# A change to a kernel

A Trainium2 kernel in raw Bass. Each change is traced through the code before it is run; then its result is given, and at the end why.

## The inputs

The reference program's inputs, by name, type and shape:

~~~text
x: float32 [32, 128, 128]
ctx_1024: float32 [32, 128, 128]
mask_BxS2_bf1: bool [32, 128]
g_xattn: float32 [2]
g_ffn: float32 [2]
L0_xattn_wq: float32 [128, 128]
L0_xattn_bq: float32 [128]
L0_xattn_wk: float32 [128, 128]
L0_xattn_bk: float32 [128]
L0_xattn_wv: float32 [128, 128]
L0_xattn_bv: float32 [128]
L0_xattn_wo: float32 [128, 128]
L0_xattn_bo: float32 [128]
L0_ffn_gate_w: float32 [128, 8]
L0_ffn_gate_b: float32 [8]
L0_ffn_w1: float32 [8, 128, 512]
L0_ffn_b1: float32 [8, 512]
L0_ffn_w2: float32 [8, 512, 128]
L0_ffn_b2: float32 [8, 128]
L1_xattn_Wq: float32 [128, 128]
L1_xattn_bq: float32 [128]
L1_xattn_Wk: float32 [128, 128]
L1_xattn_bk: float32 [128]
L1_xattn_Wv: float32 [128, 128]
L1_xattn_bv: float32 [128]
L1_xattn_Wo: float32 [128, 128]
L1_xattn_bo: float32 [128]
L1_ffn_W1: float32 [8, 128, 512]
L1_ffn_b1: float32 [8, 512]
L1_ffn_W2: float32 [8, 512, 128]
L1_ffn_b2: float32 [8, 128]
L1_ffn_Wr: float32 [128, 8]
L1_ffn_br: float32 [8]
~~~

## The kernel

This version passes the check below. Parts that the changes do not touch are left out, as marked.

~~~python
import numpy as np
from contextlib import ExitStack
import concourse.bass as bass
from concourse import mybir
from concourse.alu_op_type import AluOpType as ALU
class Tile:
    def __init__(self, layer, lap, v):
        self.layer, self.lap, self.v = layer, lap, v
    def at(self, k):
        v = self.v + k
        return Tile(self.layer, self.lap + v // 4, v % 4)
    @property
    def i(self):
        return self.lap * 4 + self.v
    @property
    def u(self):
        return self.v % 2
    def count(self, n_tiles):
        return self.lap * 4 + (self.v + n_tiles * self.layer)
    def laps2(self, n_tiles):
        return self.lap * 2 + (self.v // 2 + self.layer * len(range(self.u, n_tiles, 2)))
    def laps4(self, n_tiles):
        return self.lap + self.layer * len(range(self.v, n_tiles, 4))
class Group:
    def __init__(self, layer, turn, ring):
        self.layer, self.turn, self.ring = layer, turn, ring
    def at(self, k):
        r = self.ring + k
        return Group(self.layer, self.turn + r // 3, r % 3)
    @property
    def g(self):
        return self.turn * 3 + self.ring
    def count(self, n_groups):
        return self.turn * 3 + (self.ring + n_groups * self.layer)
    def laps(self, n_groups):
        return self.turn + self.layer * len(range(self.ring, n_groups, 3))
def wait(eng, sem, value):
    if isinstance(value, int) and value <= 0:
        return
    eng.wait_ge(sem, value)
def alone(eng, sem, value):
    wait(eng, sem, value)
    if not isinstance(value, int):
        eng.nop(nofuse=True)
def flamingo_kernel(nc, x, ctx_1024, mask_BxS2_bf1, g_xattn, g_ffn,
# ... lines 46 to 49 left out
    f32, bf16, u8 = mybir.dt.float32, mybir.dt.bfloat16, mybir.dt.uint8
    i32, u32 = mybir.dt.int32, mybir.dt.uint32
    ACT = mybir.ActivationFunctionType
    AX = mybir.AxisListType.X
    NB, S, DM = x.shape
    H, DK = 16, 8
    GB = 2
    NG = NB // GB
    W = GB * S
    NP = H // 2
    PRODUCTS = [(0, 0), (0, 1), (0, 2), (1, 0), (1, 1), (2, 0)]
    NPR = len(PRODUCTS)
    RUNS = [(0, 3), (3, 2), (5, 1)]
    RP = 2 * NPR * DK
    RS = RP + 3
    RT = RS + 6
    E, F = L0_ffn_w1.shape[0], L0_ffn_w1.shape[2]
    FC = F // 128
    T = 128
    NT = NB * S // T + E - 1
    EPS = 1e-5
    SCALE = float(np.float32(1.0) / np.sqrt(np.float32(DK)))
    FILL = 1e8
# ... lines 73 to 76 left out
    with stack:
        def sb(name, shape, dt=f32):
            return stack.enter_context(nc.sbuf_tensor(name, shape, dt))
        def sem(name):
            return stack.enter_context(nc.semaphore(name))
        def row(ap):
            return ap.rearrange("(a n) -> a n", a=1)
        x_sb = sb("x_sb", [128, NB, DM])
        wT = sb("wT", [128, 8, DM])
        bnat = sb("bnat", [4, DM])
        bperm = sb("bperm", [4, DM])
        bcol = sb("bcol", [128, 4])
        bvr = sb("bvr", [128, 2, DM])
        bor = sb("bor", [128, 2, DM])
        gr = sb("gr", [128, 4])
        tg = sb("tg", [128, 4])
        gw = sb("gw", [128, 2, E])
        gb = sb("gb", [128, 2, E])
        ident = sb("ident", [128, 128])
        identb = sb("identb", [128, 128], bf16)
        half = sb("half", [128, 2])
        ones_m = sb("ones_m", [128, 4, 32])
        maskrep = sb("maskrep", [128, NB * S], u8)
        mask8 = sb("mask8", [NB, S], u8)
        mval = sb("mval", [NB, S])
        mparts = sb("mparts", [NB, 3, S], bf16)
        mres = sb("mres", [NB, S])
        B1, B2, W2 = F, F + FC, F + FC + DM
        EW = W2 + FC * DM
        ex = sb("ex", [128, E, EW])
        b1T = sb("b1T", [128, 2, E * FC])
        b1n = sb("b1n", [E * FC, 2, 128])
        tri = sb("tri", [128, 128])
        ones = sb("ones", [128, 256])
        e_row = sb("e_row", [128, NB, E])
        t_row = sb("t_row", [1, NT, E])
        e_int, t_int = sb("e_int", [128, NB, E], i32), sb("t_int", [1, NT, E], i32)
        top, gsum, gate = sb("top", [128, NB]), sb("gsum", [128, NB]), sb("gate", [128, NB])
        below, expd = sb("below", [128, NB, E]), sb("expd", [128, NB, E])
        notop, first, chosen = sb("notop", [128, NB, E]), sb("first", [128, NB]), sb("chosen", [128, NB, E], bf16)
        tot, cum, pos = sb("tot", [128, E, NB]), sb("cum", [128, E, NB]), sb("pos", [128, E, NB])
        cnt, cumn, tiles, cumt, off = (sb(n, [128, E]) for n in ("cnt", "cumn", "tiles", "cumt", "off"))
        cnt_i = sb("cnt_i", [128, 2, E], i32)
        slot_f, slot_i = sb("slot_f", [128, NB]), sb("slot_i", [128, NB], i32)
        within_i, tile_i = sb("within_i", [128, NB], i32), sb("tile_i", [128, NB], i32)
        within, tile = sb("within", [128, NB], bf16), sb("tile", [128, NB], bf16)
        count_i, count_f = sb("count_i", [128, 128], i32), sb("count_f", [128, 128])
        q1_i, q1 = sb("q1_i", [128, 1], i32), sb("q1", [128, 1])
        spare_i, spare = sb("spare_i", [128, NT], i32), sb("spare", [128, NT])
        at_slot = sb("at_slot", [128, NB, T], bf16)
        wnat = at_slot[:, :, :].rearrange("q b t -> q (b t)")[:, 0:2 * 8 * DM].bitcast(f32).rearrange(
            "p (m n) -> p m n", m=8)
        at_tile = sb("at_tile", [128, NB, NT], bf16)
        token_parts = sb("token_parts", [128, NB, 2, NT], bf16)
        count_b = sb("count_b", [128, 128], bf16)
        tri_b, ones_b = sb("tri_b", [128, 128], bf16), sb("ones_b", [128, 128], bf16)
        row1, id1, empty = sb("row1", [128, NT]), sb("id1", [128, NT]), sb("empty", [128, NT])
        idx = sb("idx", [128, NT, 2], u32)
        past, texp_f, texp = sb("past", [1, NT, E]), sb("texp_f", [1, NT]), sb("texp", [1, NT], i32)
        XR = 4
        stg = [sb(f"stg{v}", [128, EW]) for v in range(XR)]
        xs = [sb(f"xs{v}", [128, DM]) for v in range(XR)]
        xsT = [sb(f"xsT{u}", [128, T]) for u in range(2)]
        hT = [sb(f"hT{u}", [128, FC, T]) for u in range(2)]
        ys = [sb(f"ys{u}", [128, DM]) for u in range(2)]
        yg = [sb(f"yg{j}", [128, GB, DM]) for j in range(3)]
        ixr = [sb(f"ixr{v}", [128, 1], u32) for v in range(XR)]
        ixw = [sb(f"ixw{u}", [128, 1], u32) for u in range(2)]
        Qst = [sb(f"Qst{j}", [128, NP, 2, GB, S], bf16) for j in range(3)]
        Kst = [sb(f"Kst{j}", [128, NP, GB, S], bf16) for j in range(3)]
        Vm = [sb(f"Vm{j}", [128, GB, 4, 128]) for j in range(3)]
        cg = [sb(f"cg{j}", [128, GB, DM]) for j in range(3)]
        cgT = [sb(f"cgT{j}", [128, W]) for j in range(3)]
        xn = sb("xn", [128, GB, DM])
        xn2g = sb("xn2g", [128, GB, DM])
        xT = sb("xT", [128, W])
        Qf, Kf = sb("Qf", [128, W]), sb("Kf", [128, W])
        qres, kres = sb("qres", [128, W]), sb("kres", [128, W])
        qp, kp = sb("qp", [128, 3, W], bf16), sb("kp", [128, 3, W], bf16)
        P = sb("P", [128, 4, 512])
        negm = sb("negm", [128, GB, 2, NP])
        nres = sb("nres", [128, GB, 2, NP])
        negp = sb("negp", [128, GB, 2, 3, NP], bf16)
        mT = sb("mT", [48, GB, 128], bf16)
        R = sb("R", [128, GB, 128])
        cT = sb("cT", [128, GB, 128])
        st1, st2 = sb("st1", [128, GB, 6]), sb("st2", [128, GB, 6])
        mv1, mv2 = sb("mv1", [128, GB, 2]), sb("mv2", [128, GB, 2])
        ve1, ve2 = sb("ve1", [128, GB]), sb("ve2", [128, GB])
        rs1, rs2 = sb("rs1", [128, GB]), sb("rs2", [128, GB])
        x2T = sb("x2T", [128, W])
        logits = sb("logits", [128, NB, E])
        SB = [stack.enter_context(nc.psum_tensor(f"SB{i}", [128, 512], f32)) for i in range(2)]
        ST = [stack.enter_context(nc.psum_tensor(f"ST{i}", [128, 512], f32)) for i in range(2)]
        PV = [stack.enter_context(nc.psum_tensor(f"PV{i}", [128, 512], f32)) for i in range(2)]
        M = [stack.enter_context(nc.psum_tensor(f"M{i}", [128, 512], f32)) for i in range(2)]
        q_dram = nc.dram_tensor("q_parts", [3, 3, 2 * DK, NP * 2 * W], bf16, kind="Internal").ap()
        k_dram = nc.dram_tensor("k_parts", [3, 3, 2 * DK, NP * W], bf16, kind="Internal").ap()
        m_dram = nc.dram_tensor("mask_parts", [3, NB * S], bf16, kind="Internal").ap()
        xn2_dram = nc.dram_tensor("tokens_normed", [NB * S, DM], f32, kind="Internal").ap()
        y_dram = nc.dram_tensor("expert_outputs", [NB * S + NT * T, DM], f32, kind="Internal").ap()
        s_ex, s_b1l, s_b1t, s_b1s = (sem(n) for n in ("experts_loaded", "b1_loaded", "b1_transposed", "b1_stored"))
        s_ri, s_rt = sem("route_constants"), sem("route_steps")
        s_rx, s_rc, s_slot = sem("route_exp"), sem("route_counts"), sem("slots_ready")
        s_oh, s_id1, s_inv, s_tok = sem("slot_one_hot"), sem("slots_tokens_summed"), sem("token_steps"), sem("slots_tokens")
        s_ixr, s_ixw = sem("read_index_copied"), sem("write_index_copied")
        s_sg = sem("stage_filled")
        s_xl = [sem(f"tile_loaded{v}") for v in range(XR)]
        s_ysw = [sem(f"tile_written{u}") for u in range(2)]
        s_ft, s_fte, s_f1, s_fg, s_f2, s_fy = (sem(n) for n in (
            "tile_transposed", "tileT_stored", "hidden_done", "hidden_gelu", "expert_done", "expert_stored"))
        s_yg, s_xu = [sem(f"expert_rows_loaded{j}") for j in range(3)], sem("x_updated")
        s_w, s_x, s_b, s_mk = sem("w_loaded"), sem("x_loaded"), sem("small_loaded"), sem("mask_loaded")
        s_c = [sem(f"ctx_loaded{j}") for j in range(3)]
        s_bk = sem("bias_columns_loaded")
        s_id, s_cst, s_set = sem("ident_steps"), sem("constants_ready"), sem("setup_steps")
        s_tg, s_wtp, s_wte, s_wo_s = sem("tanh_ready"), sem("w_transposed"), sem("w_stored"), sem("out_w_scaled")
        s_mst, s_mpw = sem("mask_steps"), sem("mask_parts_written")
        s_st1, s_pw1, s_xn = sem("norm1_stats"), sem("norm1_rstd"), sem("xn_ready")
        s_v1, s_v2, s_ag1, s_ag2 = sem("norm1_eps"), sem("norm2_eps"), sem("norm1_bn"), sem("norm2_bn")
        s_xT, s_xTe = sem("xT_done"), sem("xT_stored")
        s_cTp, s_cTe = sem("ctxT_done"), sem("ctxT_stored")
        s_q, s_qf, s_k, s_kf, s_v, s_vm = (sem(n) for n in ("q_done", "q_stored", "k_done", "k_stored", "v_done", "v_stored"))
        s_qs, s_ks = sem("q_split"), sem("k_split")
        s_qi, s_ki, s_ni = sem("q_split_steps"), sem("k_split_steps"), sem("max_split_steps")
        s_sl, s_gt, s_rk = sem("slot_steps"), sem("gate_steps"), sem("route_rows")
        s_qt, s_kt = sem("q_rest"), sem("k_rest")
        s_qw, s_kw = [sem(f"q_parts_in_dram{j}") for j in range(3)], [sem(f"k_parts_in_dram{j}") for j in range(3)]
        s_qr, s_kr = [sem(f"q_stack_loaded{j}") for j in range(3)], [sem(f"k_stack_loaded{j}") for j in range(3)]
        s_s, s_max = sem("scores_done"), sem("max_done")
        s_ns, s_mTp, s_mTe = sem("max_split"), sem("max_transposed"), sem("max_stored")
        s_md = [sem(f"max_rows_loaded{b}") for b in range(GB)]
        s_st, s_exp, s_pv = sem("shifted_scores_done"), sem("exp_done"), sem("pv_done")
        s_rec, s_nrm, s_wo, s_xa = sem("recip_done"), sem("ctx_normed"), sem("out_proj_done"), sem("x_added")
        s_xb = sem("out_bias_added")
        s_st2, s_pw2, s_xn2 = sem("norm2_stats"), sem("norm2_rstd"), sem("xn2_ready")
        s_dz, s_bT, s_bp, s_bc = (sem(n) for n in ("dram_zeroed", "bias_transposed", "bias_permuted", "bias_columns"))
        s_qz, s_kz, s_rows = sem("q_stack_zero"), sem("stack_ends_set"), sem("standing_rows_set")
        s_x2k = sem("xn2_kept")
        s_x2T, s_x2Te, s_lg, s_lga = sem("xn2T_done"), sem("xn2T_stored"), sem("logits_done"), sem("logits_stored")
        s_out = sem("out_written")
        expert_ins = [(L0_ffn_w1, L0_ffn_b1, L0_ffn_w2, L0_ffn_b2), (L1_ffn_W1, L1_ffn_b1, L1_ffn_W2, L1_ffn_b2)]
        NEX = 2 * FC + 1
        EX_STEPS = list(range(-1, 2)) + list(range(NG - 5, NG + 1))
        assert len(EX_STEPS) == NEX
        TWO_ONES = float(np.array([0x3F803F80], np.uint32).view(np.float32)[0])
        NXD = 4
        def span(gr_):
            return bass.ds(gr_.g * GB, GB) if not isinstance(gr_.g, int) else slice(gr_.g * GB, gr_.g * GB + GB)
        def tokens(gr_):
            n = GB * S
            return bass.ds(gr_.g * n, n) if not isinstance(gr_.g, int) else slice(gr_.g * n, gr_.g * n + n)
        def one(index):
            return bass.ds(index, 1) if not isinstance(index, int) else slice(index, index + 1)
        def cols(gr_):
            return bass.ds(gr_.g * W, W) if not isinstance(gr_.g, int) else slice(gr_.g * W, gr_.g * W + W)
        def turns(layer, step):
            def parts(g):
                return {"A0": -5 <= g <= NG - 6, "A1": -4 <= g <= NG - 5, "A2": -3 <= g <= NG - 4,
                        "A3": -2 <= g <= NG - 3, "B": -1 <= g <= NG - 2, "C": 0 <= g <= NG - 1, "D": 1 <= g <= NG, "D2": 2 <= g <= NG + 1}
            first, rounds = 2, (NG - 5) // 3
            for g in range(-5, first):
                step(Group(layer, g // 3, g % 3), **parts(g))
            yield rounds, lambda i: [step(Group(layer, i + (first + u) // 3, (first + u) % 3), **parts(first))
                                     for u in range(3)]
            for g in range(first + 3 * rounds, NG + 2):
                step(Group(layer, g // 3, g % 3), **parts(g))
        def experts(eng, L, step):
            for i in range(-2, 2):
                step(Tile(L, i // 4, i % 4), T2=True, F1=i >= -1, F2=i >= 0)
            rounds = (NT - 4) // 4
            with eng.Fori(0, rounds) as h:
                for u in range(2, 6):
                    step(Tile(L, h + u // 4, u % 4), T2=True, F1=True, F2=True)
            for i in range(2 + 4 * rounds, NT):
                step(Tile(L, i // 4, i % 4), T2=i + 2 < NT, F1=i + 1 < NT, F2=True)
        def attention(eng, layer, step):
            for n, body in turns(layer, step):
                with eng.Fori(0, n) as i:
                    body(i)
# ... lines 257 to 267 left out
            def expert_load(L, part):
                w1, b1, w2, b2 = expert_ins[L]
                c = part % FC
                if part < FC:
                    sp.dma_start(ex[:, :, c * 128:(c + 1) * 128],
                                 w1[:, :, c * 128:(c + 1) * 128].rearrange("e p n -> p e n")).then_inc(s_ex, 16)
                elif part < 2 * FC:
                    sp.dma_start(ex[:, :, W2 + c * DM:W2 + (c + 1) * DM],
                                 w2[:, c * 128:(c + 1) * 128, :].rearrange("e p n -> p e n")).then_inc(s_ex, 16)
                else:
                    sp.dma_start(ex[:, :, B2:W2], b2.partition_broadcast(128)).then_inc(s_ex, 16)
# ... lines 279 to 284 left out
            def max_rows(gr_, b):
                alone(sp, s_mTe, gr_.count(NG) * GB + b + 1)
                for s in range(2):
                    sp.dma_start(Qst[gr_.ring][RS + 3 * s:RS + 3 * s + 3, :, s, b, :],
                                 mT[24 * s:24 * s + 24, b, :]).then_inc(s_md[b], 16)
            def rows_load(gr_, N):
                alone(sp, s_xu, (N - 2) * GB)
                sp.dma_start(yg[gr_.ring][:, :, :], y_dram[tokens(gr_)].rearrange("(b s) d -> s b d", s=S)
                             ).then_inc(s_yg[gr_.ring], 16)
# ... lines 294 to 350 left out
        def k_loads(gr_):
            plain, masked = len(RUNS) * 16, (len(RUNS) + 1) * 16
            if gr_.layer == 0:
                return (gr_.turn + 1) * plain
            return len(range(gr_.ring, NG, 3)) * plain + (gr_.turn + 1) * masked
        @block.gpsimd
        def _(pool):
# ... lines 358 to 370 left out
            def split(src, res, parts, steps, base, done):
                pool.tensor_copy(parts(0), src).then_inc(steps, 1)
                pool.wait_ge(steps, base + 1)
                pool.tensor_tensor(res, src, parts(0), ALU.subtract).then_inc(steps, 1)
                alone(pool, steps, base + 2)
                pool.tensor_copy(parts(1), res).then_inc(steps, 1)
                pool.wait_ge(steps, base + 3)
                pool.tensor_tensor(parts(2), res, parts(1), ALU.subtract).then_inc(done, 1)
            def first_rest(src, res, parts, rounded, rest, N):
                pool.wait_ge(rounded, 2 * N + 1)
                pool.tensor_tensor(res, src, parts[:, 0, :], ALU.subtract).then_inc(rest, 1)
            def last_part(res, parts, rounded, done, N):
                pool.wait_ge(rounded, 2 * N + 2)
                pool.tensor_tensor(parts[:, 2, :], res, parts[:, 1, :], ALU.subtract).then_inc(done, 1)
            def max_split(gr_, b):
                n = gr_.count(NG) * GB + b
                pool.wait_ge(s_max, gr_.count(NG) * 8 + 4 * b + 4)
                alone(pool, s_mTp, n - 1)
                split(negm[:, b, :, :], nres[:, b, :, :], lambda t: negp[:, b, :, t, :], s_ni, n * 3, s_ns)
            def rstd(stats, mv, ve, rs, s_stat, s_v, s_pw, N):
                alone(pool, s_stat, N + 1)
                pool.tensor_scalar_add(ve[:, :], mv[:, :, 1], EPS).then_inc(s_v, 1)
                pool.wait_ge(s_v, N + 1)
                pool.tensor_tensor(rs[:, :], ve[:, :], half[:, :], ALU.pow).then_inc(s_pw, 1)
            def step(c, A0, A1, A2, A3, B, C, D, D2):
# ... lines 396 to 402 left out
                N = a.count(NG)
# ... lines 404 to 422 left out
            pool.memset(ones[:, :], 1.0).then_inc(s_ri, 1)
            pool.iota(count_i[:, :], pattern=[[1, 128]], base=0, channel_multiplier=0).then_inc(s_ri, 1)
            pool.iota(q1_i[:, :], pattern=[[0, 1]], base=1, channel_multiplier=1).then_inc(s_ri, 1)
            pool.iota(spare_i[:, :], pattern=[[T, NT]], base=NB * S + 1, channel_multiplier=1).then_inc(s_ri, 1)
# ... lines 427 to 433 left out
            def read_tile(t):
                alone(pool, s_ixr, t.count(NT) + 1)
                pool.indirect_dma_start(
                    out=xs[t.v][:, :], out_offset=None, in_=xn2_dram[:, :],
                    in_offset=bass.IndirectOffsetOnAxis(ap=ixr[t.v][:, :], axis=0)).then_inc(s_xl[t.v], 16)
            def slot_step(t, T2, F1, F2):
                if isinstance(t.i, int) and t.i == -2:
                    for k in range(2, 4):
                        read_tile(t.at(k))
                if not isinstance(t.i, int) or t.i + 4 < NT:
                    read_tile(t.at(4))
                if F2:
                    alone(pool, s_ixw, t.count(NT) + 1)
                    alone(pool, s_fy, t.count(NT) + 1)
                    pool.indirect_dma_start(
                        out=y_dram[:, :], out_offset=bass.IndirectOffsetOnAxis(ap=ixw[t.u][:, :], axis=0),
                        in_=ys[t.u][:, :], in_offset=None).then_inc(s_ysw[t.u], 16)
            for L in range(2):
                attention(pool, L, step)
# ... lines 453 to 455 left out
        def _(act):
# ... lines 457 to 467 left out
            def first_part(gr_, src, parts, ready, written, each, rounded):
                N = gr_.count(NG)
                act.wait_ge(ready, N + 1)
                if not (isinstance(N, int) and N == 0):
                    before = Group(0, (NG - 1) // 3, (NG - 1) % 3) if isinstance(gr_.g, int) and gr_.g == 0 else gr_.at(-1)
                    act.wait_ge(written[before.ring], (before.laps(NG) + 1) * each)
                act.activation(parts[:, 0, :], src[:, :], ACT.Copy).then_inc(rounded, 1)
            def second_part(gr_, res, parts, rest, rounded):
                act.wait_ge(rest, gr_.count(NG) + 1)
                act.activation(parts[:, 1, :], res[:, :], ACT.Copy).then_inc(rounded, 1)
            def keep_max(gr_, b):
                n = gr_.count(NG) * GB + b
                act.wait_ge(s_mTp, n + 1)
                wait(act, s_md[b], (gr_.count(NG)) * 32)
                act.activation(mT[:, b, :], M[b][0:48, 0:64].bitcast(bf16), ACT.Copy).then_inc(s_mTe, 1)
            def step(c, A0, A1, A2, A3, B, C, D, D2):
                s, a, d = c.at(1), c.at(3), c.at(-1)
                for n in range(8):
# ... lines 486 to 490 left out
                    if n == 0 and A2:
                        act.wait_ge(s_xT, a.count(NG) + 1)
                        wait(act, s_q, a.count(NG))
                        act.activation(xT[:, :], M[0][:, 0:W], ACT.Copy).then_inc(s_xTe, 1)
                    if n == 1:
                        if C:
                            keep_max(c, 1)
                        if A2:
                            act.wait_ge(s_q, a.count(NG) + 1)
                            wait(act, s_qs, a.count(NG))
                            act.activation(Qf[:, :], M[0][:, 0:W], ACT.Identity, scale=SCALE,
                                           bias=bcol[:, 2 * a.layer:2 * a.layer + 1]).then_inc(s_qf, 1)
                            first_part(a, Qf, qp, s_qf, s_qw, 32, s_qi)
                    if n == 2 and A2:
                        act.wait_ge(s_cTp, a.count(NG) + 1)
                        wait(act, s_v, a.count(NG) - 2)
                        act.activation(cgT[a.ring][:, :], M[1][:, 0:W], ACT.Copy).then_inc(s_cTe, 1)
                    if n == 3 and A2:
                        second_part(a, qres, qp, s_qt, s_qi)
                    if n == 3 and A2:
                        if a.layer == 0:
                            act.wait_ge(s_k, a.count(NG) + 1)
                            wait(act, s_ks, a.count(NG))
                            act.activation(Kf[:, :], M[0][:, 0:W], ACT.Identity, bias=bcol[:, 1:2]).then_inc(s_kf, 1)
                    if n == 4 and A2:
                        first_part(a, Kf, kp, s_kf, s_kw, 16, s_ki)
                    if n == 5 and B:
                        keep_max(s, 0)
                    if n == 6 and A2:
                        second_part(a, kres, kp, s_kt, s_ki)
                    if n == 7 and D:
                        act.wait_ge(s_x2T, d.count(NG) + 1)
                        wait(act, s_lg, d.count(NG))
                        act.activation(x2T[:, :], M[1][:, 0:W], ACT.Copy).then_inc(s_x2Te, 1)
            def slot_step(t, T2, F1, F2):
                if T2:
                    t2 = t.at(2)
                    n = t2.count(NT)
                    act.wait_ge(s_ft, n + 1)
                    wait(act, s_f1, n - 1)
                    act.activation(xsT[t2.u][:, :], M[t2.u][:, 0:T], ACT.Copy).then_inc(s_fte, 1)
                if F1:
                    t1 = t.at(1)
                    n = t1.count(NT)
                    act.wait_ge(s_f1, n + 1)
                    wait(act, s_f2, n - 1)
                    for c in range(FC):
                        last = act.activation(hT[t1.u][:, c, :], SB[t1.u][:, c * T:(c + 1) * T], ACT.Gelu,
                                              bias=stg[t1.v][:, B1 + c:B1 + c + 1])
                    last.then_inc(s_fg, 1)
            act.wait_ge(s_wo_s, 5)
            for L in range(2):
                attention(act, L, step)
                act.wait_ge(s_rt, L * 16 + 2)
                act.activation(expd[:, :, :], below[:, :, :], ACT.Exp).then_inc(s_rx, 1)
                act.wait_ge(s_oh, L * 4 + 1)
                act.activation(token_parts[:, :, 1, :], at_tile[:, :, :], ACT.Copy, scale=q1[:, :]).then_inc(s_oh, 1)
                experts(act, L, slot_step)
            for g in range(NG):
                act.wait_ge(s_xu, (NG + g + 1) * GB)
                act.dma_start(out[g * GB:g * GB + GB].rearrange("b s d -> s b d"),
                              x_sb[:, g * GB:g * GB + GB, :]).then_inc(s_out, 16)
        @block.vector
        def _(dve):
            for L in range(2):
                for n in range(4):
                    m = 4 * L + n
                    dve.wait_ge(s_wtp, m + 1)
                    src = M[m % 2][:, 0:128]
                    if n < 2:
                        for s in range(2):
                            last = dve.tensor_copy(wT[:, m, :].rearrange("p (s d k e) -> p s d k e", s=2, d=DK, k=4)[:, s],
                                                   src.rearrange("p (e s k d) -> p s d k e", s=2, d=DK, k=4)[:, s])
                        last.then_inc(s_wte, 1)
                    else:
                        dve.tensor_copy(wT[:, m, :], src).then_inc(s_wte, 1)
            dve.wait_ge(s_tg, 1)
            dve.wait_ge(s_wte, 8)
            dve.wait_ge(s_bk, 4 * 16)
            for s in range(2):
                last = dve.tensor_copy(bperm[:, :].rearrange("p (s d k e) -> p s d k e", s=2, d=DK, k=4)[:, s],
                                       bnat[:, :].rearrange("p (e s k d) -> p s d k e", s=2, d=DK, k=4)[:, s])
            last.then_inc(s_bp, 1)
            dve.wait_ge(s_bT, 1)
            dve.tensor_copy(bcol[:, :], M[0][:, 0:4]).then_inc(s_bc, 1)
            dve.wait_ge(s_bc, 1)
            for L in range(2):
                dve.tensor_scalar(wT[:, 4 * L + 3, :], wT[:, 4 * L + 3, :], tg[:, L:L + 1], None, ALU.mult).then_inc(s_wo_s, 1)
                dve.tensor_scalar(bor[:, L, :], bor[:, L, :], tg[:, L:L + 1], None, ALU.mult).then_inc(s_wo_s, 1)
            dve.tensor_scalar(bcol[:, :].rearrange("p (l n) -> p l n", n=2)[:, :, 0],
                              bcol[:, :].rearrange("p (l n) -> p l n", n=2)[:, :, 0], SCALE, None, ALU.mult).then_inc(s_wo_s, 1)
            def standing_rows():
                for j in range(3):
                    if j == 0:
                        dve.wait_ge(s_qz, 1)
                    dve.wait_ge(s_kz, 2 * j + 1)
                    dve.memset(Kst[j][96:96 + 3, :, :, :].rearrange("r p b k -> r (p b k)").bitcast(f32), 0.0).then_inc(s_rows, 1)
                    dve.memset(Qst[j][96:96 + 3, :, :, :, :].rearrange("r p s b q -> r (p s b q)").bitcast(f32), TWO_ONES).then_inc(s_rows, 1)
            def norm(gr_, b):
                n = gr_.count(NG) * GB + b
                dve.wait_ge(s_pv, gr_.count(NG) * 8 + 4 * b + 4)
                dve.reciprocal(R[:, b, :], PV[b][:, 128:256]).then_inc(s_rec, 1)
                dve.wait_ge(s_rec, n + 1)
                wait(dve, s_wo, n - 1)
                dve.tensor_tensor(cT[:, b, :], PV[b][:, 0:128], R[:, b, :], ALU.mult).then_inc(s_nrm, 1)
            def x_add(gr_, b):
                n = gr_.count(NG) * GB + b
                dve.wait_ge(s_wo, n + 1)
                dve.wait_ge(s_xb, gr_.count(NG) + 1)
                at = one(gr_.g * GB + b)
                dve.tensor_tensor(x_sb[:, at, :], x_sb[:, at, :],
                                  PV[b][:, 256:384].rearrange("p (o n) -> p o n", o=1), ALU.add).then_inc(s_xa, 1)
            def x_update(gr_, layer, N, j):
                dve.wait_ge(s_yg[j], (gr_.turn + 1 + (layer - 1) * len(range(j, NG, 3))) * 16)
                for b in range(GB):
                    at = one(gr_.g * GB + b)
                    dve.scalar_tensor_tensor(x_sb[:, at, :], yg[j][:, b:b + 1, :], gate[:, at], x_sb[:, at, :],
                                             ALU.mult, ALU.add).then_inc(s_xu, 1)
            def stats(gr_, st, mv, s_stat, s_agg, s_used, N):
                alone(dve, s_used, N)
                for b in range(GB):
                    dve.bn_stats(st[:, b, :], x_sb[:, one(gr_.g * GB + b), :].rearrange("p o n -> p (o n)")).then_inc(s_stat, 1)
                for b in range(GB):
                    alone(dve, s_stat, N * GB + b + 1)
                    last = dve.bn_aggr(mv[:, b, :], st[:, b, :])
                last.then_inc(s_agg, 1)
            def normed(gr_, mv, rs, to, done):
                for b in range(GB):
                    last = dve.tensor_scalar(to(b), x_sb[:, one(gr_.g * GB + b), :], mv[:, b, 0:1], rs[:, b:b + 1],
                                             ALU.subtract, ALU.mult)
                last.then_inc(done, 1)
            def step(c, A0, A1, A2, A3, B, C, D, D2):
                s, l, a, d, e, a1 = c.at(1), c.at(2), c.at(3), c.at(-1), c.at(-2), c.at(4)
                for n in range(8):
# ... lines 625 to 654 left out
                    if n == 4 and A2 and a.layer == 1:
                        dve.wait_ge(s_k, a.count(NG) + 1)
                        wait(dve, s_ks, a.count(NG))
                        dve.scalar_tensor_tensor(Kf[:, :], M[0][:, 0:W], bcol[:, 3:4], maskrep[:, cols(a)],
                                                 ALU.add, ALU.mult).then_inc(s_kf, 1)
                    if n == 4:
                        if D:
# ... lines 662 to 686 left out
            def mask_parts():
                dve.wait_ge(s_mk, 32)
                dve.tensor_scalar(mval[:, :], mask8[:, :], FILL, -FILL, ALU.mult, ALU.add).then_inc(s_mst, 1)
                dve.wait_ge(s_mst, 1)
                dve.tensor_copy(mparts[:, 0, :], mval[:, :]).then_inc(s_mst, 1)
                dve.wait_ge(s_mst, 2)
                dve.tensor_tensor(mres[:, :], mval[:, :], mparts[:, 0, :], ALU.subtract).then_inc(s_mst, 1)
                dve.wait_ge(s_mst, 3)
                dve.tensor_copy(mparts[:, 1, :], mres[:, :]).then_inc(s_mst, 1)
                dve.wait_ge(s_mst, 4)
                dve.tensor_tensor(mparts[:, 2, :], mres[:, :], mparts[:, 1, :], ALU.subtract).then_inc(s_mst, 1)
            def route(L):
                R0 = L * 16
                n = [R0]
                def then(ins):
                    n[0] += 1
                    ins.then_inc(s_rt, 1)
                    dve.wait_ge(s_rt, n[0])
# ... lines 705 to 714 left out
                then(dve.tensor_tensor(below[:, :, :], logits[:, :, :], every(top[:, :]), ALU.subtract))
                then(dve.tensor_scalar(notop[:, :, :], below[:, :, :], 0.0, float(E), ALU.is_lt, ALU.mult))
                then(dve.tensor_tensor(notop[:, :, :], notop[:, :, :], e_row[:, :, :], ALU.add))
                then(dve.tensor_reduce(first[:, :], notop[:, :, :], AX, ALU.min))
                then(dve.tensor_tensor(chosen[:, :, :], e_row[:, :, :], every(first[:, :]), ALU.is_equal))
                dve.wait_ge(s_rc, L + 1)
                then(dve.tensor_copy(tot[:, :, :], PV[0][:, 256:512].rearrange("p (b e) -> p e b", e=E)))
                then(dve.tensor_reduce(cnt[:, :], tot[:, :, :], AX, ALU.add))
                dve.tensor_scalar(cnt_i[:, 0, :], cnt[:, :], float(T - 1), None, ALU.add).then_inc(s_set, 1)
                dve.wait_ge(s_set, L * 5 + 1)
                dve.tensor_scalar(cnt_i[:, 1, :], cnt_i[:, 0, :], T.bit_length() - 1, None, ALU.arith_shift_right).then_inc(s_set, 1)
                dve.wait_ge(s_set, L * 5 + 2)
                dve.tensor_copy(tiles[:, :], cnt_i[:, 1, :]).then_inc(s_set, 1)
                dve.wait_ge(s_set, L * 5 + 3)
                dve.tensor_tensor_scan(cumt[:, :], ones[:, 0:E], tiles[:, :], 0.0, ALU.mult, ALU.add).then_inc(s_set, 1)
                dve.tensor_tensor_scan(cumn[:, :], ones[:, 0:E], cnt[:, :], 0.0, ALU.mult, ALU.add).then_inc(s_set, 1)
                dve.wait_ge(s_set, L * 5 + 5)
                then(dve.tensor_tensor(off[:, :], cumt[:, :], tiles[:, :], ALU.subtract))
                then(dve.scalar_tensor_tensor(off[:, :], off[:, :], float(T), cumn[:, :], ALU.mult, ALU.subtract))
                then(dve.tensor_tensor(off[:, :], off[:, :], cnt[:, :], ALU.add))
                then(dve.tensor_tensor_scan(cum[:, :, :].rearrange("p e b -> p (e b)"), ones[:, :],
                                            tot[:, :, :].rearrange("p e b -> p (e b)"), 0.0, ALU.mult, ALU.add))
                then(dve.tensor_tensor(pos[:, :, :], cum[:, :, :], tot[:, :, :], ALU.subtract))
                then(dve.tensor_tensor(pos[:, :, :], pos[:, :, :], by_e(off[:, :]), ALU.add))
                then(dve.tensor_tensor(pos[:, :, :], PV[0][:, 0:256].rearrange("p (b e) -> p e b", e=E), pos[:, :, :], ALU.add))
                then(dve.tensor_tensor(pos[:, :, :], pos[:, :, :], chosen[:, :, :].rearrange("p b e -> p e b"), ALU.mult))
                assert n[0] == R0 + 16
                dve.tensor_reduce(slot_f[:, :], pos[:, :, :].rearrange("p e b -> p b e"), AX, ALU.add).then_inc(s_sl, 1)
                dve.tensor_tensor(past[:, :, :], t_row[:, :, :],
                                  cumt[0:1, :].rearrange("p (o e) -> p o e", o=1).to_broadcast([1, NT, E]), ALU.is_ge).then_inc(s_sl, 1)
                dve.wait_ge(s_sl, L * 4 + 2)
                dve.tensor_copy(slot_i[:, :], slot_f[:, :]).then_inc(s_sl, 1)
                dve.tensor_reduce(texp_f[:, :], past[:, :, :], AX, ALU.add).then_inc(s_sl, 1)
                dve.wait_ge(s_sl, L * 4 + 4)
                if L == 1:
                    dve.wait_ge(s_sg, NT)
                dve.tensor_scalar(texp[:, :], texp_f[:, :], float(E - 1), None, ALU.min).then_inc(s_slot, 1)
                I0 = L * 9
                dve.tensor_scalar(within_i[:, :], slot_i[:, :], T - 1, None, ALU.bitwise_and).then_inc(s_inv, 1)
                dve.tensor_scalar(tile_i[:, :], slot_i[:, :], T.bit_length() - 1, None, ALU.arith_shift_right).then_inc(s_inv, 1)
                dve.wait_ge(s_inv, I0 + 2)
                dve.tensor_copy(tile[:, :], tile_i[:, :]).then_inc(s_inv, 1)
                dve.tensor_copy(within[:, :], within_i[:, :]).then_inc(s_inv, 1)
                dve.wait_ge(s_inv, I0 + 4)
                spread = lambda a, n: a.rearrange("p (b o) -> p b o", o=1).to_broadcast([128, NB, n])
                counting = lambda n: count_b[:, 0:n].rearrange("p (o n) -> p o n", o=1).to_broadcast([128, NB, n])
                dve.tensor_tensor(at_tile[:, :, :], counting(NT), spread(tile[:, :], NT), ALU.is_equal).then_inc(s_oh, 1)
                dve.wait_ge(s_slot, L + 1)
                dve.wait_ge(s_oh, L * 4 + 1)
                dve.tensor_tensor(token_parts[:, :, 0, :], at_tile[:, :, :], spread(count_b[:, 0:NB], NT), ALU.mult).then_inc(s_oh, 1)
                dve.tensor_tensor(at_slot[:, :, :], counting(T), spread(within[:, :], T), ALU.is_equal).then_inc(s_oh, 1)
                dve.wait_ge(s_rx, L + 1)
                dve.tensor_reduce(gsum[:, :], expd[:, :, :], AX, ALU.add).then_inc(s_gt, 1)
                dve.wait_ge(s_gt, L * 3 + 1)
                dve.reciprocal(gate[:, :], gsum[:, :]).then_inc(s_gt, 1)
                dve.wait_ge(s_gt, L * 3 + 2)
                dve.tensor_scalar(gate[:, :], gate[:, :], tg[:, 2 + L:3 + L], None, ALU.mult).then_inc(s_gt, 1)
                dve.wait_ge(s_gt, L * 3 + 3)
                if L == 0:
                    mask_parts()
                dve.wait_ge(s_id1, L + 1)
                dve.tensor_copy(row1[:, :], M[0][:, NT:2 * NT]).then_inc(s_inv, 1)
                dve.wait_ge(s_inv, I0 + 5)
                dve.scalar_tensor_tensor(id1[:, :], M[0][:, 0:NT], float(S), row1[:, :], ALU.mult, ALU.add).then_inc(s_inv, 1)
                dve.wait_ge(s_inv, I0 + 6)
                dve.tensor_scalar(idx[:, :, 0], id1[:, :], 1.0, -1.0, ALU.max, ALU.add).then_inc(s_inv, 1)
                dve.tensor_scalar(empty[:, :], id1[:, :], 0.0, None, ALU.is_equal).then_inc(s_inv, 1)
                dve.wait_ge(s_inv, I0 + 8)
                dve.tensor_tensor(empty[:, :], empty[:, :], spare[:, :], ALU.mult).then_inc(s_inv, 1)
                dve.wait_ge(s_inv, I0 + 9)
                dve.scalar_tensor_tensor(idx[:, :, 1], id1[:, :], -1.0, empty[:, :], ALU.add, ALU.add).then_inc(s_tok, 1)
                dve.wait_ge(s_tok, L + 1)
            def read_index(t):
                wait(dve, s_ft, t.count(NT) - 3)
                dve.tensor_copy(ixr[t.v][:, :], idx[:, one(t.i), 0]).then_inc(s_ixr, 1)
            def slot_step(t, T2, F1, F2):
                if isinstance(t.i, int) and t.i == -2:
                    for k in range(2, 4):
                        read_index(t.at(k))
                if not isinstance(t.i, int) or t.i + 4 < NT:
                    read_index(t.at(4))
                if T2:
                    t2 = t.at(2)
                    e = dve.value_load(texp[0:1, one(t2.i)], min_val=0, max_val=E - 1)
                    wait(dve, s_fy, t2.count(NT) - 3)
                    dve.tensor_copy(stg[t2.v][:, :], ex[:, bass.ds(e, 1), :].rearrange("p o n -> p (o n)")).then_inc(s_sg, 1)
                if F2:
                    n = t.count(NT)
                    dve.wait_ge(s_f2, n + 1)
                    wait(dve, s_ysw[t.u], t.laps2(NT) * 16)
                    dve.tensor_copy(ixw[t.u][:, :], idx[:, one(t.i), 1]).then_inc(s_ixw, 1)
                    dve.tensor_tensor(ys[t.u][:, :], ST[t.u][:, 0:DM], stg[t.v][:, B2:W2], ALU.add).then_inc(s_fy, 1)
            dve.wait_ge(s_ri, 2)
            dve.tensor_copy(e_row[:, :, :], e_int[:, :, :]).then_inc(s_rk, 1)
            dve.tensor_copy(t_row[:, :, :], t_int[:, :, :]).then_inc(s_rk, 1)
            dve.wait_ge(s_ri, 8)
            dve.tensor_copy(count_f[:, :], count_i[:, :]).then_inc(s_rk, 1)
            dve.tensor_copy(count_b[:, :], count_i[:, :]).then_inc(s_rk, 1)
            dve.tensor_copy(tri_b[:, :], tri[:, :]).then_inc(s_rk, 1)
            dve.tensor_copy(ones_b[:, :], ones[:, 0:128]).then_inc(s_rk, 1)
            dve.tensor_copy(q1[:, :], q1_i[:, :]).then_inc(s_rk, 1)
            dve.tensor_copy(spare[:, :], spare_i[:, :]).then_inc(s_rk, 1)
            dve.wait_ge(s_b1t, 1)
            dve.tensor_copy(b1T[:, :, :], M[1][:, 0:2 * E * FC].rearrange("p (l n) -> p l n", l=2)).then_inc(s_b1s, 1)
            dve.wait_ge(s_rk, 8)
            for L in range(2):
                attention(dve, L, step)
                route(L)
                dve.wait_ge(s_ex, (L + 1) * NEX * 16)
                dve.wait_ge(s_b1s, L + 2)
                experts(dve, L, slot_step)
            for g in range(NG):
                x_update(Group(2, g // 3, g % 3), 2, NG + g, g % 3)
        @block.tensor
        def _(pe):
            pe.wait_ge(s_id, 3)
            for m in range(8):
                if m == 0:
                    pe.wait_ge(s_w, 8 * 16)
                wait(pe, s_wte, m - 1)
                pe.transpose(M[m % 2][:, 0:128], wnat[:, m, :], ident[:, :]).then_inc(s_wtp, 1)
            pe.wait_ge(s_wte, 8)
            pe.wait_ge(s_bp, 1)
            pe.transpose(M[0][:, 0:4], bperm[:, :], ident[0:4, 0:4]).then_inc(s_bT, 1)
            pe.wait_ge(s_wo_s, 5)
            pe.wait_ge(s_cst, 9)
            pe.wait_ge(s_b1l, 32)
            for L in range(2):
                last = pe.transpose(M[1][:, 32 * L:32 * L + 32], b1n[:, L, :], ident[0:32, 0:32])
            last.then_inc(s_b1t, 1)
            pe.wait_ge(s_b1s, 1)
            def scores(gr_, n):
                m, b, k = gr_.count(NG) * 8 + n, n // 4, n % 4
                if n == 0:
                    if isinstance(gr_.g, int) and gr_.count(NG) == 0:
                        pe.wait_ge(s_rows, 6)
                    pe.wait_ge(s_qr[gr_.ring], (gr_.laps(NG) + 1) * len(RUNS) * 16)
                    pe.wait_ge(s_kr[gr_.ring], k_loads(gr_))
                wait(pe, s_max, m - 1)
                q, kk = Qst[gr_.ring], Kst[gr_.ring]
                for e in range(2):
                    for s in range(2):
                        c0 = (2 * e + s) * 128
                        last = pe.matmul(SB[n % 2][:, c0:c0 + 128], q[0:RS, 2 * k + e, s, b, :], kk[0:RS, 2 * k + e, b, :],
                                         start=True, stop=True)
                last.then_inc(s_s, 1)
            def shifted(gr_, n):
                m, b, k = gr_.count(NG) * 8 + n, n // 4, n % 4
                if k == 0:
                    pe.wait_ge(s_md[b], (gr_.count(NG) + 1) * 32)
                wait(pe, s_exp, m - 1)
                for e in range(2):
                    last = pe.matmul(ST[n % 2][:, 256 * e:256 * e + 256], Kst[gr_.ring][0:RT, 2 * k + e, b, :],
                                     Qst[gr_.ring][0:RT, 2 * k + e, :, b, :], start=True, stop=True)
                last.then_inc(s_st, 1)
# ... lines 870 to 883 left out
            def out_proj(gr_, b):
                pe.wait_ge(s_nrm, gr_.count(NG) * GB + b + 1)
                pe.matmul(PV[b][:, 256:384], cT[:, b, :], wT[:, 4 * gr_.layer + 3, :], start=True, stop=True).then_inc(s_wo, 1)
            def max_rows(gr_, b):
                alone(pe, s_ns, gr_.count(NG) * GB + b + 1)
                pe.transpose(M[b][0:48, 0:64].bitcast(bf16), negp[:, b, :, :, :].rearrange("q s t p -> q (s t p)"),
                             identb[:, :]).then_inc(s_mTp, 1)
            def step(c, A0, A1, A2, A3, B, C, D, D2):
                s, l, a, d, e = c.at(1), c.at(2), c.at(3), c.at(-1), c.at(-2)
                N = a.count(NG)
# ... lines 894 to 954 left out
                            elif C:
                                pe.wait_ge(s_mTe, c.count(NG) * GB + 2)
                            for b in range(GB):
                                last = pe.transpose(M[1][:, 128 * b:128 * b + 128], xn2g[:, b, :], ident[:, :])
                            last.then_inc(s_x2T, 1)
            def slot_step(t, T2, F1, F2):
                if T2:
                    t2 = t.at(2)
                    n = t2.count(NT)
                    pe.wait_ge(s_xl[t2.v], (t2.laps4(NT) + 1) * 16)
                    wait(pe, s_fte, n - 1)
                    pe.transpose(M[t2.u][:, 0:T], xs[t2.v][:, :], ident[:, :]).then_inc(s_ft, 1)
                if F1:
                    t1 = t.at(1)
                    n = t1.count(NT)
                    pe.wait_ge(s_fte, n + 1)
                    pe.wait_ge(s_sg, n + 1)
                    wait(pe, s_fg, n - 1)
                    for c in range(FC):
                        last = pe.matmul(SB[t1.u][:, c * T:(c + 1) * T], stg[t1.v][:, c * 128:(c + 1) * 128], xsT[t1.u][:, :],
                                         start=True, stop=True)
                    last.then_inc(s_f1, 1)
                if F2:
                    n = t.count(NT)
                    pe.wait_ge(s_fg, n + 1)
                    wait(pe, s_fy, n - 1)
                    for c in range(FC):
                        last = pe.matmul(ST[t.u][:, 0:DM], hT[t.u][:, c, :],
                                         stg[t.v][:, W2 + c * DM:W2 + (c + 1) * DM],
                                         start=(c == 0), stop=(c == FC - 1))
                    last.then_inc(s_f2, 1)
            for L in range(2):
                attention(pe, L, step)
                pe.wait_ge(s_rt, L * 16 + 6)
                pe.wait_ge(s_ri, 5)
                pe.wait_ge(s_xa, NB * (L + 1))
                pe.matmul(PV[0][:, 0:256], tri_b[:, :], chosen[:, :, :].rearrange("p b e -> p (b e)"), start=True, stop=True)
                pe.matmul(PV[0][:, 256:512], ones_b[:, :], chosen[:, :, :].rearrange("p b e -> p (b e)"),
                          start=True, stop=True).then_inc(s_rc, 1)
                pe.wait_ge(s_lga, NG * (L + 1))
                pe.wait_ge(s_x2Te, NG * (L + 1))
                pe.wait_ge(s_oh, L * 4 + 4)
                for b in range(NB):
                    last = pe.matmul(M[0][:, 0:2 * NT], at_slot[:, b, :], token_parts[:, b, :, :].rearrange("p n t -> p (n t)"),
                                     start=(b == 0), stop=(b == NB - 1))
                last.then_inc(s_id1, 1)
                pe.wait_ge(s_tok, L + 1)
                experts(pe, L, slot_step)
                if L == 0:
                    pe.wait_ge(s_fy, NT)
                    pe.wait_ge(s_slot, 1)
_INS = ["x", "ctx_1024", "mask_BxS2_bf1", "g_xattn", "g_ffn",
        "L0_xattn_wq", "L0_xattn_bq", "L0_xattn_wk", "L0_xattn_bk", "L0_xattn_wv", "L0_xattn_bv", "L0_xattn_wo",
        "L0_xattn_bo", "L0_ffn_gate_w", "L0_ffn_gate_b", "L0_ffn_w1", "L0_ffn_b1", "L0_ffn_w2", "L0_ffn_b2",
        "L1_xattn_Wq", "L1_xattn_bq", "L1_xattn_Wk", "L1_xattn_bk", "L1_xattn_Wv", "L1_xattn_bv", "L1_xattn_Wo",
        "L1_xattn_bo", "L1_ffn_W1", "L1_ffn_b1", "L1_ffn_W2", "L1_ffn_b2", "L1_ffn_Wr", "L1_ffn_br"]
def kernel(**inputs):
    import numpy as _np
    import concourse.bacc as _bacc
    from concourse import mybir as _mybir
    from concourse.bass_utils import run_bass_kernel_spmd as _run
    nc = _bacc.Bacc("TRN2", target_bir_lowering=False, num_devices=1)
    arrays, args = {}, []
    for name in _INS:
        a = _np.ascontiguousarray(inputs[name])
        if a.dtype == _np.bool_:
            a = a.view(_np.uint8)
        arrays[f"in_{name}_dram"] = a
        args.append(nc.dram_tensor(f"in_{name}_dram", a.shape, _mybir.dt.from_np(a.dtype), kind="ExternalInput").ap())
    out = nc.dram_tensor("out_0_dram", inputs["x"].shape, _mybir.dt.float32, kind="ExternalOutput").ap()
    flamingo_kernel(nc, *args, out)
    r = _run(nc, [arrays], core_ids=[0])
    return r.results[0]["out_0_dram"]
~~~

## The check

Each version is built for the chip and then run in the instruction-level simulator with its race detector on. The run must end, and the outputs must be finite and agree with the reference within bounds. A version can fail by a data race, a semaphore race, a deadlock, NaN or inf, wrong values, a read of memory that it has not written, or a refusal by the build. The simulator fills memory that was never written with NaN and refuses most reads of bytes that still belong to an earlier tile. The race detector takes semaphore waits and drains, with what follows from them, as order. Queue order serves between TensorE's matmuls and transposes, except in the row-tile case below; on another engine it does not order a compute instruction's write after an earlier compute instruction's read, whatever the distance. It also counts as data races, when nothing orders them, two engines on one PSUM bank and 32-partition quadrant, reads included; two matmuls from different row tiles of one tiling mode into one bank and quadrant; and two Pool instructions in which different Q7 cores both read or both write the same 16 partitions, the cores being counted from each operand's start partition. A wait on an engine's compute instruction covers its earlier compute instructions. Most reads of SBUF or PSUM bytes last written under another tensor's name are refused, padding included.

## Change 1, to the kernel above

~~~diff
--- before.py
+++ after.py
@@ -119,7 +119,7 @@
         cnt_i = sb("cnt_i", [128, 2, E], i32)
         slot_f, slot_i = sb("slot_f", [128, NB]), sb("slot_i", [128, NB], i32)
         within_i, tile_i = sb("within_i", [128, NB], i32), sb("tile_i", [128, NB], i32)
-        within, tile = sb("within", [128, NB], bf16), sb("tile", [128, NB], bf16)
+        within, tile = sb("within", [128, NB]), sb("tile", [128, NB], bf16)
         count_i, count_f = sb("count_i", [128, 128], i32), sb("count_f", [128, 128])
         q1_i, q1 = sb("q1_i", [128, 1], i32), sb("q1", [128, 1])
         spare_i, spare = sb("spare_i", [128, NT], i32), sb("spare", [128, NT])
@@ -178,7 +178,7 @@
         s_ex, s_b1l, s_b1t, s_b1s = (sem(n) for n in ("experts_loaded", "b1_loaded", "b1_transposed", "b1_stored"))
         s_ri, s_rt = sem("route_constants"), sem("route_steps")
         s_rx, s_rc, s_slot = sem("route_exp"), sem("route_counts"), sem("slots_ready")
-        s_oh, s_id1, s_inv, s_tok = sem("slot_one_hot"), sem("slots_tokens_summed"), sem("token_steps"), sem("slots_tokens")
+        s_oh, s_tp, s_as, s_id1, s_inv, s_tok = sem("tile_one_hot"), sem("token_parts_ready"), sem("slot_one_hot"), sem("slots_tokens_summed"), sem("token_steps"), sem("slots_tokens")
         s_ixr, s_ixw = sem("read_index_copied"), sem("write_index_copied")
         s_sg = sem("stage_filled")
         s_xl = [sem(f"tile_loaded{v}") for v in range(XR)]
@@ -543,8 +543,8 @@
                 attention(act, L, step)
                 act.wait_ge(s_rt, L * 16 + 2)
                 act.activation(expd[:, :, :], below[:, :, :], ACT.Exp).then_inc(s_rx, 1)
-                act.wait_ge(s_oh, L * 4 + 1)
-                act.activation(token_parts[:, :, 1, :], at_tile[:, :, :], ACT.Copy, scale=q1[:, :]).then_inc(s_oh, 1)
+                act.wait_ge(s_oh, L + 1)
+                act.activation(token_parts[:, :, 1, :], at_tile[:, :, :], ACT.Copy, scale=q1[:, :]).then_inc(s_tp, 1)
                 experts(act, L, slot_step)
             for g in range(NG):
                 act.wait_ge(s_xu, (NG + g + 1) * GB)
@@ -760,9 +760,10 @@
                 counting = lambda n: count_b[:, 0:n].rearrange("p (o n) -> p o n", o=1).to_broadcast([128, NB, n])
                 dve.tensor_tensor(at_tile[:, :, :], counting(NT), spread(tile[:, :], NT), ALU.is_equal).then_inc(s_oh, 1)
                 dve.wait_ge(s_slot, L + 1)
-                dve.wait_ge(s_oh, L * 4 + 1)
-                dve.tensor_tensor(token_parts[:, :, 0, :], at_tile[:, :, :], spread(count_b[:, 0:NB], NT), ALU.mult).then_inc(s_oh, 1)
-                dve.tensor_tensor(at_slot[:, :, :], counting(T), spread(within[:, :], T), ALU.is_equal).then_inc(s_oh, 1)
+                dve.wait_ge(s_oh, L + 1)
+                dve.tensor_tensor(token_parts[:, :, 0, :], at_tile[:, :, :], spread(count_b[:, 0:NB], NT), ALU.mult).then_inc(s_tp, 1)
+                for b in range(NB):
+                    dve.tensor_scalar(at_slot[:, b, :], count_b[:, :], within[:, b:b + 1], None, ALU.is_equal).then_inc(s_as, 1)
                 dve.wait_ge(s_rx, L + 1)
                 dve.tensor_reduce(gsum[:, :], expd[:, :, :], AX, ALU.add).then_inc(s_gt, 1)
                 dve.wait_ge(s_gt, L * 3 + 1)
@@ -993,8 +994,9 @@
                           start=True, stop=True).then_inc(s_rc, 1)
                 pe.wait_ge(s_lga, NG * (L + 1))
                 pe.wait_ge(s_x2Te, NG * (L + 1))
-                pe.wait_ge(s_oh, L * 4 + 4)
+                pe.wait_ge(s_tp, (L + 1) * 2)
                 for b in range(NB):
+                    pe.wait_ge(s_as, L * NB + b + 1)
                     last = pe.matmul(M[0][:, 0:2 * NT], at_slot[:, b, :], token_parts[:, b, :, :].rearrange("p n t -> p (n t)"),
                                      start=(b == 0), stop=(b == NB - 1))
                 last.then_inc(s_id1, 1)
~~~

### Trace

**Step 1, the hunks in order.**
- Hunk 1: `within` changes from bf16 to fp32, `[128, NB]`.
- Hunk 2: `s_oh` is renamed "tile_one_hot". Two semaphores are added, `s_tp` and `s_as`, the latter named "slot_one_hot".
- Hunk 3: ACT waits `s_oh >= L + 1`, and its `token_parts[:, :, 1, :]` write increments `s_tp`.
- Hunk 4: DVE waits `s_oh >= L + 1`. `token_parts[:, :, 0, :]` increments `s_tp`. The single `at_slot` compare becomes NB `tensor_scalar` compares, one `s_as` increment each.
- Hunk 5: PE waits `s_tp >= (L + 1) * 2`, then `s_as >= L * NB + b + 1` before each matmul into `M[0]`.

**Step 2, shapes.** `assert len(EX_STEPS) == NEX` gives 9 = 2·FC + 1, so FC = 4 and F = 512. The transpose of `b1n` with `ident[0:32, 0:32]` gives E·FC = 32, so E = 8. `PV[0][:, 0:256]` holds NB·E, so NB = 32. DM and S are 128. NT = 32 + 7 = 39, W = 256, EW = 512 + 4 + 128 + 512 = 1156.

**Step 3, does the space hold?** `within` grows from 64 to 128 bytes per partition. Bytes after the change:
- `x_sb` through `mres`: 31032.
- `ex` 36992, `b1T` 256, `b1n` 1024, `tri` 512, `ones` 1024: running 70840.
- Routing buffers `e_row` through `tile_i`: 12448, running 83288.
- `within` 128, `tile` 64, counts 1024, `q1` pair 8, spares 312: 84824.
- `at_slot` 8192, `at_tile` 2496, `token_parts` 4992, `count_b`/`tri_b`/`ones_b` 768, `row1`/`id1`/`empty` 468, `idx` 312, `past`/`texp_f`/`texp` 1560: 103612.
- `stg` 18496, `xs` 2048, `xsT` 1024, `hT` 4096, `ys` 1024, `yg` 3072, index copies 24: 133396.
- `Qst` 24576, `Kst` 12288, `Vm` 12288, `cg` 3072, `cgT` 3072: 188692.
- `xn`, `xn2g`, `xT` 3072, `Qf`/`Kf` 2048, rests 2048, `qp`/`kp` 3072, `P` 8192: 207124.
- `negm`, `nres`, `negp` 448, `mT` 512, `R`/`cT` 2048, the norm smalls 160, `x2T` 1024, `logits` 1024: 212340.

The Trainium skill's SBUF page gives about 208 KiB usable, 212992 bytes. That leaves 652 bytes. If each tensor were rounded up to 32 bytes, the odd sizes (`stg`, `ixr`, `ixw`, `ve1` and the like) would add about 556, giving 212896, still 96 under. Any rounding to 64 would already have overflowed the version that passes. The sum fits with a thin margin, resting on no unprinted allocation in lines 73 to 76.

**Step 4, semaphore count.** The printed declarations give 119, the lists included (`s_xl` 4, `s_qw`/`s_kw`/`s_qr`/`s_kr` 12, `s_c` 3). With two more it is 121 against the 256 on the core, of which some are reserved. Closed.

**Step 5, who writes `within`?** `dve.tensor_copy(within[:, :], within_i[:, :])` writes fp32 from int32 values 0 to 127. It is the fourth `s_inv` step, and `dve.wait_ge(s_inv, I0 + 4)` stands before any compare, so the same-engine read-after-write on a pointer scalar is covered. `count_b` was waited by `dve.wait_ge(s_rk, 8)`. The printed lines have no other reader of `within`.

**Step 6, is the new operand legal and its value right?** `dve.tensor_scalar(at_slot[:, b, :], count_b[:, :], within[:, b:b + 1], None, ALU.is_equal)` has bf16 input and output in SBUF and a `[128, 1]` fp32 scalar. VectorE reads a pointer scalar at its own dtype. Both sides are integers below 128, exact in bf16 and fp32. For b = 0, 15 and 31 the result is `count[n] == within[p, b]` over n in 0..127, exactly the slice that the broadcast compare gave. All start at partition 0, so there are no differing quadrants. The output overlaps no input.

**Step 7, `s_oh`.** DVE now increments it once per layer, at `at_tile`. ACT and DVE wait for 1 in layer 0 and 2 in layer 1. The old four increments per layer were `at_tile`, two DVE writes and one ACT write; all three others have moved. Could layer 1's increment meet layer 0's ACT wait? It comes after DVE's wait on `s_id1`, which needs PE past `s_tp >= 2`, which needs ACT's layer-0 write after that very wait. Ordered.

**Step 8, `s_tp`.** Its increments come from DVE and ACT, in no mutual order. PE waits for 2, the whole sum for layer 0, so neither can be missing. Layer 1's increments lie behind `s_id1 >= 1`, thus behind PE's wait; then 4 is again the whole sum. No partial value is waited for.

**Step 9, `s_as`.** DVE alone increments it. Layer 0: matmul b = 0 waits 1, b = 15 waits 16, b = 31 waits 32. Layer 1: 33, 48, 64. Could a later compare's increment stand in for an earlier one? ScalarE/VectorE queues are strict FIFO, and a wait on a compute instruction covers the earlier compute ones. Each value therefore has one meaning.

**Step 10, what does PE lose by starting early?** The old wait for all four increments also covered earlier DVE work. `s_as >= L * NB + 1` covers everything DVE did before compare 0, attention's `M[0]` reads included, and `s_tp` covers ACT's earlier reads. During the matmuls DVE does compares, `gsum`, `gate` and `mask_parts`, all SBUF; its next PSUM read is `M[0]` after `dve.wait_ge(s_id1, L + 1)`. ACT goes on to `slot_step`, whose `M` read waits for `s_ft`, set by PE after `s_tok`. No bank conflict follows.

**Step 11, overlap inside `at_slot`.** PE reads block b, 256 bytes per partition, while DVE writes later blocks. The bytes are disjoint. The bank `M[0]` is touched only by this group: `start=(b == 0)`, then accumulation, with waits but no other matmul between. A stall does not clear the written-bits.

**Step 12, reuse in layer 1.** Is the write of `within` in layer 1 ordered after the 32 layer-0 reads? Queue order would not do it. The chain is compare 31 → `s_as` 32 → PE's last matmul → `s_id1` 1 → DVE's wait. The same chain covers `at_slot`; `s_tp` 2 joins it for `at_tile` and `token_parts`, and ACT's layer-1 write comes after `s_oh >= 2`. The `wnat` view of `at_slot` belongs to one tensor and was last read by PE transposes that DVE's setup waited for with `s_wtp`.

**Step 13, can anything hang?** DVE needs nothing from PE between `at_tile` and the last compare. ACT needs only `s_oh`. PE then gets `s_tp` and 32 `s_as` increments. DVE's `s_rx` comes from an earlier ACT instruction. No cycle is present.

**Step 14, weighing.** Parts of `route` and `step` are left out, but the old increments of `s_oh` are all accounted for. The riskiest new access is PE's read of `at_slot[:, b, :]` during later compares, closed by `pe.wait_ge(s_as, L * NB + b + 1)`; the reuse of `within` is closed by `dve.wait_ge(s_id1, L + 1)`. The residual doubt is the thin SBUF margin. The forecast is a pass.

Verdict before the run: it passes the check (chance of passing: 90 in 100).

### Result

The version was refused by the build.

~~~text
AssertionError: ran out of SBUF while allocating tensor logits (dt.float32[128, 32, 8]); need 1024B, have 960B (base=228384, top=229344)
  line 1027, in kernel: flamingo_kernel(nc, *args, out)
  line 168, in flamingo_kernel: logits = sb("logits", [128, NB, E])
  line 79, in sb: return stack.enter_context(nc.sbuf_tensor(name, shape, dt))
~~~

## Trying a fix

The message's last allocation, `logits`, needs 32 · 8 · 4 = 1024 bytes per partition; from base 228384 to top 229344 only 960 remain, 64 too few. Change 1 made `within` fp32, so its 32 columns take 128 bytes instead of 64. Without those 64 the room was exactly 1024. The total in step 3 of the trace missed this limit. A repair must free 64 bytes; this one leaves the compares their fp32 scalar. `slot_f` is fp32, `[128, NB]`, and after `slot_i` is copied from it the printed lines do not read it; `dve.wait_ge(s_sl, L * 4 + 4)` covers that copy before `within` is written. Making `within` another name for `slot_f` frees 128 bytes and touches neither `logits` nor a compare.

~~~diff
--- before.py
+++ after.py
@@ -120,5 +120,5 @@
         slot_f, slot_i = sb("slot_f", [128, NB]), sb("slot_i", [128, NB], i32)
         within_i, tile_i = sb("within_i", [128, NB], i32), sb("tile_i", [128, NB], i32)
-        within, tile = sb("within", [128, NB]), sb("tile", [128, NB], bf16)
+        within, tile = slot_f, sb("tile", [128, NB], bf16)
         count_i, count_f = sb("count_i", [128, 128], i32), sb("count_f", [128, 128])
         q1_i, q1 = sb("q1_i", [128, 1], i32), sb("q1", [128, 1])
~~~

The base before `logits` should fall by 128 to 228256, leaving 1088 bytes for 1024. The new risk is reuse: layer 1's reduction into `slot_f` must follow layer 0's compares, which `s_as` 32, PE's last matmul and DVE's wait on `s_id1` order. All accesses carry one tensor's name. A left-out later reader of `slot_f`, or a fault in the 32 compares that the refusal hid, remains possible but unlikely. Chance of passing: 91 in 100.

The patched version passed the check.

The pass confirms that the version with `within` as another name for `slot_f` fits and runs clean in the simulator; it was not run on a chip. The new base of 228256 is arithmetic, not printed by the run. The patch cures the shortage and keeps the fp32 scalar and the 32 compares. It gives up separate storage for `slot_f` and `within`. The first NB columns of `row1`, written only after `dve.wait_ge(s_id1, L + 1)`, would by the printed code be another place; that version was not run.

## Why change 1 failed

The deciding rule is that an allocation must end at or below top; it comes from the message. The code adds that `sb` enters each tensor into one `stack`, so a buffer that is no longer read still holds its bytes and the growth of `within` moves all later tensors up. Before the change, with `within` in bf16, the last tensor ended exactly at the limit, with no byte to spare.

On a chip. The build refuses this version, so no program exists and nothing reaches a chip.

The trace in hindsight. Step 3 went wrong. Its raw sum of 212340 bytes and its 556 bytes of rounding to 32 both recount correctly. The error is the limit: "about 208 KiB usable, 212992 bytes" was taken as exact, and "still 96 under" was closed on it.

The message's top is 32 below 224 KiB (229376). If 16384 bytes of scratch lie below the tensors, the base leaves 212000 bytes before `logits`, where the padded sum gives 211872. On that reading another 128 bytes are in use whose source is not printed. Together 160 bytes were missing, so the step's 96 spare bytes are really a shortage of 64.

The rounded total of 212896 against a figure that the Trainium skill's SBUF page itself marks with "≈" should have left the step open, and the chance well below 90. Step 14 named the thin margin but ranked it as a residual doubt. Its "riskiest new access" was not what decided the case; the patched version passed with that access unchanged. The reuse of `within` in step 12 matters more there, since the same chain now also protects `slot_f`.

To carry over. When a change enlarges an SBUF tensor and the padded total comes within a few hundred bytes of the nominal 208 KiB, treat the fit as unproved: that figure is approximate, and here, by the padded sum, 160 bytes of it were not available to the listed tensors.
